# A change to a kernel

A Trainium2 kernel in Tile. Each change is traced through the code before it is run; then its result is given, and at the end why.

## The inputs

The reference program's inputs, by name, type and shape:

~~~text
x: float32 [16, 128, 1024]
ctx_4096: float32 [16, 128, 1024]
mask_SxS2_bk0: bool [128, 128]
L0_xattn_w_q: float32 [1024, 1024]
L0_xattn_w_k: float32 [256, 1024]
L0_xattn_w_v: float32 [256, 1024]
L0_xattn_w_out: float32 [1024, 1024]
L0_ffn_w12: float32 [2048, 1024]
L0_ffn_b12: float32 [2048]
L0_ffn_w3: float32 [1024, 1024]
L0_ffn_b3: float32 [1024]
~~~

## The kernel

This version passes the check below. Lines that stand in the diff are not repeated here, as marked.

~~~python
from collections import deque
from contextlib import ExitStack
import concourse.bass as bass
import concourse.tile as tile
from concourse import mybir
from concourse.bass import ds, ts
from concourse.masks import make_identity
from concourse._compat import with_exitstack
F32 = mybir.dt.float32
U8 = mybir.dt.uint8
AF = mybir.ActivationFunctionType
ALU = mybir.AluOpType
AX = mybir.AxisListType
PSUM = bass.MemoryType.PSUM
P = 128
D = 1024
KC = D // P
HC = KC // 2
B = 16
S = 128
G = 8
GH = 2
GL = 4
HPG = 4
DH = 32
KV = G * DH
BLK = 4
NBLK = B // BLK
TOK = BLK * S
QSCALE = 1.0 / DH**0.5
# ... lines 31 to 38 stand in the diff
    def add(self, *gens):
        self.work.extend(gens)
    def run(self, cost):
        self.debt += cost
        while self.work and self.debt > 0:
            try:
                self.debt -= next(self.work[0])
            except StopIteration:
                self.work.popleft()
        if not self.work:
            self.debt = 0.0
    def finish(self):
        while self.work:
            self.run(1e9)
@with_exitstack
def xattn_ffn_kernel(
    ctx: ExitStack,
    tc: tile.TileContext,
    x: bass.AP,
    xT: bass.AP,
    ctxT: bass.AP,
    mask: bass.AP,
    wkv: bass.AP,
    wq: bass.AP,
    wo: bass.AP,
    w12: bass.AP,
    b12: bass.AP,
    w3: bass.AP,
    b3: bass.AP,
    out: bass.AP,
):
# ... lines 70 to 86 stand in the diff
    nc.gpsimd.memset(fmin, FMIN)
    eps = const.tile([P, 1], F32, tag="eps", name="eps")
    nc.gpsimd.memset(eps, EPS)
# ... lines 90 to 96 stand in the diff
        for i, (lhsT, rhs) in enumerate(pairs):
            nc.tensor.matmul(
                ps, lhsT, rhs, start=start and i == 0, stop=stop and i == len(pairs) - 1,
                skip_group_check=True,
            )
            yield cost
    def mean_var(xt, dst, name):
        st = small.tile([P, 2, nc.vector.BN_STATS_DIM], F32, tag="st", name=f"st_{name}")
        for h in range(2):
            nc.vector.bn_stats(st[:, h, :], xt[:, ts(h, 512)])
        mv = small.tile([P, 2], F32, tag="mv", name=f"mv_{name}")
        nc.vector.bn_aggr(mv, st)
        nc.vector.tensor_copy(dst, mv)
    def inv_std(mr):
        nc.scalar.activation(mr[:, 1, :], mr[:, 1, :], AF.Sqrt, bias=eps)
# ... lines 112 to 167 stand in the diff
        inv_std(mr)
        there = tc.dram_tile([2, BLK, P], F32, name=f"mr_dram_{b}")
        nc.sync.dma_start(there.rearrange("k t p -> p k t"), mr)
        blk["mrb"] = []
        for k in range(2):
            t = temp([TOK], f"mrb_{b}_{k}")
            nc.sync.dma_start(t, there[k].rearrange("t p -> (t p)").partition_broadcast(P))
# ... lines 175 to 181 stand in the diff
        blk = blocks[b]
        mr = blk["mr"]
        inv_std(mr)
        n = 2 * BLK
        pt = bank(f"mrt_{b}")
        nc.tensor.transpose(pt[:n, :P], mr.rearrange("p k t -> p (k t)"), ident)
        rows = temp([P], f"rows_{b}")[:n]
        nc.vector.tensor_copy(rows, pt[:n, :P])
        blk["mrb"] = []
        for k in range(2):
            ps = bank(f"mrp_{b}_{k}")
            for t in range(BLK):
                nc.tensor.matmul(ps[:, ts(t, P)], pick[:, k * BLK + t, :], rows, start=True, stop=True)
            tt = temp([TOK], f"mrb_{b}_{k}")
            nc.scalar.copy(tt, ps)
# ... lines 197 to 213 stand in the diff
        nc.vector.tensor_copy(blocks[b]["V"][:, t, :], ps[:, :KV])
    def keys(b):
        key_value(b)
        for c in range(GH):
            ps = bank(f"pk_{b}_{c}")
            yield from chain(ps, [key_pair(b, c, k) for k in range(KC)])
            put_keys(b, c, ps)
            norm(b, c)
        for t in range(BLK):
            ps = bank(f"pv_{b}_{t}")
            yield from chain(ps[:, :KV], [value_pair(b, t, k) for k in range(KC)], cost=0.48)
            put_values(b, t, ps)
            norm(b, 2 + t)
        norm(b, 6)
        norm(b, 7)
# ... lines 229 to 235 stand in the diff
                nc.tensor.matmul(pk[c], *key_pair(0, c, k), **ends)
            for t in range(BLK):
                nc.tensor.matmul(pv[t][:, :KV], *value_pair(0, t, k), **ends)
        for c in range(GH):
            put_keys(0, c, pk[c])
# ... lines 241 to 255 stand in the diff
                if 2 <= c < 6:
                    stats(b + 1, c - 2)
                if c == 6:
# ... lines 259 to 265 stand in the diff
                            nc.tensor.matmul(pq[i], *query_pair(0, i, k), start=k == 0, stop=k == KC - 1)
                            yield 0.87
                put_queries(b, c, pq[c])
                continue
            ps = bank(f"pq_{b}_{c}")
            yield from chain(ps, [query_pair(b, c, k) for k in range(KC)])
            put_queries(b, c, ps)
    OT, spilled = {}, {}
# ... lines 274 to 285 stand in the diff
        for gl in range(GL):
            nc.vector.copy_predicated(
                ps[gl],
                drop.unsqueeze(1).to_broadcast([P, HPG, S]),
                fmin.unsqueeze(1).to_broadcast([P, HPG, S]),
            )
            nmax = small.tile([P, HPG], F32, tag="nmax", name=f"nmax_{bt}_{gh}_{gl}")
            nc.vector.tensor_reduce(nmax, ps[gl], AX.X, ALU.max, negate=True)
            p = temp([HPG, S], f"p_{bt}_{gh}_{gl}")
            total = small.tile([P, HPG], F32, tag="sum", name=f"sum_{bt}_{gh}_{gl}")
            for j in range(HPG):
                nc.scalar.activation(
                    p[:, j, :], ps[gl][:, j, :], AF.Exp, bias=nmax[:, j : j + 1],
                    accum_out=total[:, j : j + 1],
                )
            inv = small.tile([P, HPG], F32, tag="inv", name=f"inv_{bt}_{gh}_{gl}")
            nc.vector.reciprocal(inv, total)
            nc.gpsimd.tensor_mul(p, p, inv.unsqueeze(2).to_broadcast([P, HPG, S]))
            numbers.append(p)
        return numbers
    def flip(bt, gh, gl, p):
        pt = bank(f"pt_{bt}_{gh}_{gl}").rearrange("p (h k) -> p h k", h=HPG)
        for j in range(HPG):
            nc.tensor.transpose(pt[:, j, :], p[:, j, :], ident)
        pT = temp([HPG, S], f"pT_{bt}_{gh}_{gl}")
# ... lines 311 to 355 stand in the diff
    after = {}
# ... lines 357 to 413 stand in the diff
        left_O(0)
        yield 0.0
    stream = Stream()
    pick = make_pick()
    first_keys()
    for t in range(BLK):
        stats(0, t)
    spread_by_PE(0, pick)
    load_ctx(1)
    stream.add(queries(0))
    stream.finish()
    pending = None
    EARLY = 4
    for b in range(NBLK):
        if b + 1 < NBLK:
            stream.add(keys(b + 1))
            if b + 2 == NBLK:
                stream.add(load_wo())
            stream.add(queries(b + 1))
# ... lines 433 to 439 stand in the diff
            if b + 2 < NBLK and i == 4:
                load_ctx(b + 2)
            p = scores(b, bt, gh)
            stream.run(share * 0.4)
            pTs = []
            for gl in range(GL):
                if pending is not None:
                    pb, pbt, pgh, pp = pending
                    pTs.append(flip(pbt, pgh, gl, pp[gl]))
                stream.run(share * 0.15)
            if pending is not None:
                values(pb, pbt, pgh, pTs)
            pending = (b, bt, gh, p)
        if b + 1 < NBLK:
            stream.finish()
    pb, pbt, pgh, pp = pending
    stream.run(9.0)
    pTs = []
    for gl in range(GL):
        pTs.append(flip(pbt, pgh, gl, pp[gl]))
# ... lines 460 to 573 stand in the diff
    from concourse.bass_utils import run_bass_kernel_spmd
    a = {k: np.asarray(v) for k, v in inputs.items()}
    wq, wo = a["L0_xattn_w_q"], a["L0_xattn_w_out"]
# ... lines 577 to 583 stand in the diff
    ins = {
        "x": a["x"],
# ... lines 586 to 595 stand in the diff
    }
    nc = bacc.Bacc("TRN2", target_bir_lowering=False, num_devices=1)
    arrays, args = {}, []
    for name, v in ins.items():
        v = np.ascontiguousarray(v)
        arrays[f"in_{name}_dram"] = v
        args.append(
            nc.dram_tensor(f"in_{name}_dram", v.shape, mybir.dt.from_np(v.dtype), kind="ExternalInput").ap()
        )
    args.append(nc.dram_tensor("out_0_dram", (B, S, D), F32, kind="ExternalOutput").ap())
    with tile.TileContext(nc) as tc:
        xattn_ffn_kernel(tc, *args)
    r = run_bass_kernel_spmd(nc, [arrays], core_ids=[0])
    return r.results[0]["out_0_dram"]
~~~

## The check

Each version is built for the chip and then run in the instruction-level simulator with its race detector on. The run must end, and the outputs must be finite and agree with the reference within bounds. A version can fail by a data race, a semaphore race, a deadlock, NaN or inf, wrong values, a read of memory that it has not written, or a refusal by the build. The simulator fills memory that was never written with NaN and refuses most reads of bytes that still belong to an earlier tile. Tile gives a tile its slot at its first write; tiles of one tag take their slots in the order in which the code first writes them, while other ready work may be reordered; a deadlock over slots is found when the kernel is built.

## Change 1, to the kernel above

~~~diff
--- before.py
+++ after.py
@@ -31,8 +31,34 @@
 FMIN = -3.4028234663852886e38
 EPS = 1e-5
 M = 1024
-NSLOT = 22
-NTMP = 13
+NUNIT = 43
+NTMP = 16
+LEFT = [
+    (6, "-", 7), (8, "+", 10), (13, "+", 15), (4, "+", 5), (0, "+", 19), (2, "+", 6), (21, "-", 7),
+    (9, "+", 11), (23, "+", 22), (1, "+", 20), (2, "+", 10), (8, "+", 26), (7, "+", 18), (19, "-", 27),
+    (12, "+", 13), (0, "+", 4), (28, "-", 31), (3, "+", 23), (14, "+", 21), (30, "+", 34), (8, "+", 30),
+    (1, "+", 33), (3, "-", 36), (11, "+", 38), (7, "+", 15), (8, "+", 12), (14, "-", 18), (26, "+", 42),
+]
+LEFT_DUE = [0, 1, 3, 4, 4, 5, 5, 6, 6, 7, 9, 9, 10, 13, 14, 16, 16, 17, 18, 18, 19, 20, 21, 21, 22, 24, 25, 25]
+RIGHT = [
+    (5, "+", 7), (0, "-", 1), (9, "-", 2), (7, "-", 6), (5, "+", 11), (4, "-", 12), (9, "-", 4), (2, "-", 0),
+    (8, "-", 15), (11, "-", 3), (2, "+", 17), (5, "+", 14), (0, "-", 4), (3, "-", 7), (21, "-", 20),
+    (6, "-", 15), (3, "+", 10), (1, "-", 21),
+]
+PRODUCTS = [
+    (16, 5, 3, 22), (17, 4, 1, 24), (0, 1, 4, 21), (18, 8, 7, 18), (20, 10, 4, 13), (22, 12, 6, 19),
+    (24, 11, 3, 11), (25, 2, 12, 0), (21, 13, 6, 10), (27, 14, 2, 23), (28, 16, 10, 14), (9, 18, 1, 4),
+    (26, 19, 9, 16), (29, 9, 2, 9), (30, 20, 8, 17), (3, 6, 5, 20), (32, 15, 0, 25), (33, 17, 5, 15),
+    (35, 4, 11, None), (36, 22, 8, 12), (37, 3, 5, 1), (39, 21, 8, 8), (40, 23, 11, 6), (5, 24, 0, 3),
+    (41, 25, 7, None), (43, 5, 7, 7),
+]
+NEGATIVE = {23, 13, 11, 9, 8}
+TERMS = {
+    16: [(23, 1)], 14: [(18, -1)], 11: [(19, 1)], 10: [(14, 1)], 9: [(13, -1), (24, -1)], 8: [(15, -1)],
+    7: [(12, 1), (16, -1)], 6: [(10, -1), (17, 1)], 5: [(8, 1), (11, -1), (16, 1)], 4: [(8, 1)],
+    3: [(13, 1), (14, 1), (22, 1)], 2: [(9, -1), (10, 1), (25, 1)], 1: [(11, 1), (21, 1)], 0: [(9, 1), (20, 1)],
+}
+NBLOCK, NPROD, LEAD = 8, 26, 10
 class Stream:
     def __init__(self):
         self.work, self.debt = deque(), 0.0
@@ -70,17 +96,16 @@
     nc = tc.nc
     ctx.enter_context(tc.manual_schedule(engines={mybir.EngineType.PE}))
     const = ctx.enter_context(tc.tile_pool(name="const", bufs=1))
-    slots = ctx.enter_context(tc.tile_pool(name="slots", bufs=NSLOT))
+    units = ctx.enter_context(tc.tile_pool(name="units", bufs=NUNIT))
     temps = ctx.enter_context(tc.tile_pool(name="temps", bufs=NTMP))
     small = ctx.enter_context(tc.tile_pool(name="small", bufs=8))
-    ps_s = ctx.enter_context(tc.tile_pool(name="ps_s", bufs=4, space=PSUM))
-    ps_g = ctx.enter_context(tc.tile_pool(name="ps_g", bufs=4, space=PSUM))
-    def slot(shape, name):
-        return slots.tile([P, *shape], F32, tag="slot", name=name)
+    psum = ctx.enter_context(tc.tile_pool(name="psum", bufs=8, space=PSUM))
+    def unit(shape, name):
+        return units.tile([P, *shape], F32, tag="unit", name=name)
     def temp(shape, name):
         return temps.tile([P, *shape], F32, tag="tmp", name=name)
-    def bank(name, pool=ps_g):
-        return pool.tile([P, 512], F32, tag="ps", name=name)
+    def bank(name):
+        return psum.tile([P, 512], F32, tag="ps", name=name)
     ident = const.tile([P, P], F32, tag="ident", name="ident")
     make_identity(nc, ident)
     fmin = const.tile([P, 1], F32, tag="fmin", name="fmin")
@@ -90,7 +115,7 @@
     drop = const.tile([P, S], U8, tag="drop", name="drop")
     b12_sb = const.tile([P, 2 * KC], F32, tag="b12", name="b12_sb")
     def load(src, shape, name):
-        t = slot(shape, name)
+        t = unit(shape, name)
         nc.sync.dma_start(t, src)
         return t
     def chain(ps, pairs, cost=0.87, start=True, stop=True):
@@ -112,56 +137,124 @@
         nc.vector.reciprocal(mr[:, 1, :], mr[:, 1, :])
     def weight_sums(Bs, name, eng):
         (B11, B12), (B21, B22) = Bs
-        T1, T2, T4 = (slot([HC, 512], f"{name}_T{i}") for i in (1, 2, 4))
-        eng.tensor_sub(T1, B12, B11)
-        eng.tensor_sub(T2, B22, T1)
-        eng.tensor_sub(B12, B22, B12)
-        eng.tensor_sub(T4, B21, T2)
+        T1, T2, T4 = ([unit([2, 512], f"{name}_T{i}_{h}") for h in range(2)] for i in (1, 2, 4))
+        for t, a, b in ((T1, B12, B11), (T2, B22, T1), (B12, B22, B12), (T4, B21, T2)):
+            for h in range(2):
+                eng.tensor_sub(t[h], a[h], b[h])
         return {1: B11, 2: B21, 3: B22, 4: T4, 5: T1, 6: T2, 7: B12}
     def left_sums(As, name, eng):
         (A11, A12), (A21, A22) = As
-        Sm = slot([4, HC, P], f"{name}_S")
-        S1, S2, S3, S4 = (Sm[:, i] for i in range(4))
+        Sm = [unit([2, HC, P], f"{name}_S{i}") for i in range(2)]
+        S1, S2, S3, S4 = Sm[0][:, 0], Sm[0][:, 1], Sm[1][:, 0], Sm[1][:, 1]
         eng.tensor_add(S1, A21, A22)
         eng.tensor_sub(S2, S1, A11)
         eng.tensor_sub(S3, A11, A21)
         eng.tensor_sub(S4, A12, S2)
         return {1: A11, 2: A12, 3: S4, 4: A22, 5: S1, 6: S2, 7: S3}
     def product(A, R, i):
-        return [(A[i][:, c, :], R[i][:, c, :]) for c in range(HC)]
-    def seven(A, R, name, pool, done):
-        b1 = bank(f"{name}_b1", pool)
+        return [(A[i][:, c, :], R[i][c // 2][:, c % 2, :]) for c in range(HC)]
+    def seven(A, R, name, done):
+        b1 = bank(f"{name}_b1")
         yield from chain(b1, product(A, R, 1), stop=False)
         p1 = temp([512], f"{name}_p1")
         nc.scalar.copy(p1, b1)
-        b6 = bank(f"{name}_b6", pool)
+        b6 = bank(f"{name}_b6")
         yield from chain(b6, product(A, R, 6))
         u1 = temp([512], f"{name}_u1")
         nc.vector.tensor_add(u1, b6, p1)
-        b5 = bank(f"{name}_b5", pool)
+        b5 = bank(f"{name}_b5")
         yield from chain(b5, product(A, R, 5), stop=False)
         u3 = temp([512], f"{name}_u3")
         nc.vector.tensor_add(u3, b5, u1)
         yield from chain(b1, product(A, R, 2), start=False)
         done((0, 0), None, b1)
-        b7 = bank(f"{name}_b7", pool)
+        b7 = bank(f"{name}_b7")
         yield from chain(b7, product(A, R, 7), stop=False)
         done((1, 1), u3, b7)
         yield from chain(b5, product(A, R, 3), start=False)
         done((0, 1), u1, b5)
         yield from chain(b7, product(A, R, 4), start=False)
         done((1, 0), u1, b7)
+    def put(eng, out, a, op, b):
+        (eng.tensor_add if op == "+" else eng.tensor_sub)(out, a, b)
+    def right_sums(Bs, name):
+        R = list(Bs)
+        for a, op, b in RIGHT:
+            t = unit([2, 512], f"{name}_R{len(R)}")
+            put(nc.vector, t, R[a], op, R[b])
+            R.append(t)
+        return R
+    class Left:
+        def __init__(self, blocks, name):
+            self.v, self.name = list(blocks), name
+        def advance(self, due):
+            while (i := len(self.v) - 16) < len(LEFT) and LEFT_DUE[i] <= due:
+                if i % 4 == 0:
+                    self.group = unit([4, 2, P], f"{self.name}_L{i // 4}")
+                a, op, b = LEFT[i]
+                t = self.group[:, i % 4]
+                put(nc.gpsimd, t, self.v[a], op, self.v[b])
+                self.v.append(t)
+    def bilinear(A, R, name, hook, finish=None, direct=None):
+        sign = {n: -1 if n in NEGATIVE else 1 for _, _, _, n in PRODUCTS if n is not None}
+        left = {n: len(TERMS.get(n, ())) + (n in sign) for n in {*sign, *TERMS}}
+        banks, have = {}, {}
+        def term(n, t, s, psum=False, own=False):
+            left[n] -= 1
+            if direct is not None and n < NBLOCK:
+                direct(n, t, s, psum, left[n] == 0)
+                return
+            if n not in have:
+                have[n] = (t, s, own)
+                return
+            (a, sa, keep), b, sb = have.pop(n), t, s
+            out = a if keep else temp([512], f"{name}_n{n}")
+            if sa == sb:
+                nc.vector.tensor_add(out, b, a)
+            elif sa > 0:
+                nc.vector.tensor_sub(out, a, b)
+            else:
+                nc.vector.tensor_sub(out, b, a)
+            have[n] = (out, sa if sa == sb else 1, True)
+            if left[n] == 0:
+                value(n, *have.pop(n)[:2])
+        def value(n, t, s):
+            if n < NBLOCK:
+                finish(n, t)
+            for m, terms in TERMS.items():
+                for k, e in terms:
+                    if k == n:
+                        term(m, t, s * e)
+        def evict(n, ps):
+            if n in TERMS and (n in have or (direct is not None and n < NBLOCK)):
+                term(n, ps, sign[n], psum=True)
+                return
+            t = temp([512], f"{name}_c{n}")
+            nc.scalar.copy(t, ps)
+            if n in TERMS:
+                term(n, t, sign[n], own=True)
+            else:
+                value(n, t, sign[n])
+        for i, (l, r, k, n) in enumerate(PRODUCTS):
+            start = k not in banks
+            if start:
+                banks[k] = bank(f"{name}_b{k}")
+            stop = not any(k == p[2] for p in PRODUCTS[i + 1 :])
+            yield from chain(banks[k], [(A.v[l][:, c, :], R[r][:, c, :]) for c in range(2)], start=start, stop=stop)
+            if n is not None and (n in TERMS or any(n == m for t in TERMS.values() for m, _ in t)):
+                evict(n, banks[k])
+            hook(i)
     blocks = [{} for _ in range(NBLK)]
     def load_ctx(b):
-        blocks[b]["ctx"] = [load(ctxT[b, h], [HC, TOK], f"ctx_{b}_{h}") for h in range(2)]
+        blocks[b]["ctx"] = [load(ctxT[b, q // 2][:, ts(q % 2, 2), :], [2, TOK], f"ctx_{b}_{q}") for q in range(4)]
     def load_x(b):
         blk = blocks[b]
-        blk["xs"] = [load(x[ds(4 * b + 2 * i, 2)].rearrange("t p d -> p t d"), [2, D], f"xs_{b}_{i}") for i in range(2)]
-        blk["xT"] = [load(xT[b, h], [HC, TOK], f"xT_{b}_{h}") for h in range(2)]
+        blk["xs"] = [load(x[BLK * b + t], [D], f"xs_{b}_{t}") for t in range(BLK)]
+        blk["xT"] = [load(xT[b, q // 2][:, ts(q % 2, 2), :], [2, TOK], f"xT_{b}_{q}") for q in range(4)]
         blk["mr"] = small.tile([P, 2, BLK], F32, tag="mra", name=f"mr_a{b}")
     def stats(b, t):
         blk = blocks[b]
-        mean_var(blk["xs"][t // 2][:, t % 2, :], blk["mr"][:, :, t], f"a{b}_{t}")
+        mean_var(blk["xs"][t], blk["mr"][:, :, t], f"a{b}_{t}")
     def spread(b):
         blk = blocks[b]
         mr = blk["mr"]
@@ -175,7 +268,7 @@
             blk["mrb"].append(t)
     def make_pick():
         n = 2 * BLK
-        pick = slot([n, P], "pick")[:n]
+        pick = unit([n, P], "pick")[:n]
         nc.vector.tensor_copy(pick, ident[:n, :n].unsqueeze(2).to_broadcast([n, n, P]))
         return pick
     def spread_by_PE(b, pick):
@@ -197,17 +290,16 @@
             blk["mrb"].append(tt)
     def norm(b, k):
         blk = blocks[b]
-        t = blk["xT"][k // HC][:, k % HC, :]
+        t = blk["xT"][k // 2][:, k % 2, :]
         nc.vector.tensor_sub(t, t, blk["mrb"][0])
         nc.vector.tensor_mul(t, t, blk["mrb"][1])
     def key_value(b):
         blk = blocks[b]
-        kv = slot([2, 2, TOK], f"kv_{b}")
-        blk["KT"], blk["V"] = kv[:, 0], kv[:, 1].rearrange("p a (t v) -> p (a t) v", t=2)
+        blk["KT"], blk["V"] = unit([GH, TOK], f"K_{b}"), unit([BLK, KV], f"V_{b}")
     def key_pair(b, c, k):
-        return wkv_sb[k // HC][:, k % HC, ts(c, P)], blocks[b]["ctx"][k // HC][:, k % HC, :]
+        return wkv_sb[k // 2][:, k % 2, ts(c, P)], blocks[b]["ctx"][k // 2][:, k % 2, :]
     def value_pair(b, t, k):
-        return blocks[b]["ctx"][k // HC][:, k % HC, ts(t, S)], wkv_sb[k // HC][:, k % HC, KV:]
+        return blocks[b]["ctx"][k // 2][:, k % 2, ts(t, S)], wkv_sb[k // 2][:, k % 2, KV:]
     def put_keys(b, c, ps):
         nc.scalar.activation(blocks[b]["KT"][:, c, :], ps, AF.Copy, scale=QSCALE)
     def put_values(b, t, ps):
@@ -229,7 +321,7 @@
     def first_keys():
         key_value(0)
         pk = [bank(f"pk_0_{c}") for c in range(GH)]
-        pv = [bank(f"pv_0_{t}", ps_s) for t in range(BLK)]
+        pv = [bank(f"pv_0_{t}") for t in range(BLK)]
         for k in range(KC):
             ends = {"start": k == 0, "stop": k == KC - 1}
             for c in range(GH):
@@ -241,15 +333,15 @@
         for t in range(BLK):
             put_values(0, t, pv[t])
     def query_pair(b, c, k):
-        return wq_sb[c // HC][k // HC][:, k % HC, ts(c % HC, P)], blocks[b]["xT"][k // HC][:, k % HC, :]
+        return wq_sb[c // HC][k // 2][:, k % 2, ts(c % HC, P)], blocks[b]["xT"][k // 2][:, k % 2, :]
     def put_queries(b, c, ps):
-        nc.scalar.copy(blocks[b]["QT"][c // HPG][:, c % HPG, :], ps)
+        nc.scalar.copy(blocks[b]["QT"][c // 2][:, c % 2, :], ps)
     def queries(b):
         blk = blocks[b]
         blk["QT"] = []
         for c in range(KC):
-            if c % HPG == 0:
-                blk["QT"].append(slot([HPG, TOK], f"QT_{b}_{c // HPG}"))
+            if c % 2 == 0:
+                blk["QT"].append(unit([2, TOK], f"QT_{b}_{c // 2}"))
             if b + 1 < NBLK:
                 if c == 1:
                     load_x(b + 1)
@@ -259,7 +351,7 @@
                     spread(b + 1)
             if b == 0 and c < HPG:
                 if c == 0:
-                    pq = [bank(f"pq_0_{i}", ps_s) for i in range(HPG)]
+                    pq = [bank(f"pq_0_{i}") for i in range(HPG)]
                     for k in range(KC):
                         norm(0, k)
                         for i in range(HPG):
@@ -274,12 +366,12 @@
     def scores(b, bt, gh):
         blk = blocks[b]
         toks = ts(bt % BLK, S)
-        ps = [bank(f"s_{bt}_{gh}_{gl}", ps_s).rearrange("p (h k) -> p h k", h=HPG) for gl in range(GL)]
+        ps = [bank(f"s_{bt}_{gh}_{gl}").rearrange("p (h k) -> p h k", h=HPG) for gl in range(GL)]
         for j in range(HPG):
             for gl in range(GL):
                 rows = ds(gl * DH, DH)
                 nc.tensor.matmul(
-                    ps[gl][:, j, :], blk["QT"][gh][rows, j, toks], blk["KT"][rows, gh, toks],
+                    ps[gl][:, j, :], blk["QT"][gh * 2 + j // 2][rows, j % 2, toks], blk["KT"][rows, gh, toks],
                     start=True, stop=True,
                 )
         numbers = []
@@ -311,45 +403,46 @@
         nc.vector.tensor_copy(pT, pt)
         return pT
     def values(b, bt, gh, pTs):
-        if bt % 2 == 0 and gh == 0:
-            OT[bt // 2] = slot([2, KC, S], f"OT_{bt // 2}")
+        if gh == 0:
+            OT[bt] = unit([KC, S], f"OT_{bt}")
         o = bank(f"o_{bt}_{gh}").rearrange("p (h k) -> p h k", h=HPG)
         for gl in range(GL):
             nc.tensor.matmul(
                 o[ds(gl * DH, DH), :, :], blocks[b]["V"][:, bt % BLK, ts(gh * GL + gl, DH)], pTs[gl],
                 start=True, stop=True,
             )
-        nc.scalar.copy(OT[bt // 2][:, bt % 2, ts(gh, HPG), :], o)
-        if bt % 2 == 1 and gh == GH - 1 and b + 1 < NBLK:
-            r = bt // 2
-            spilled[r] = tc.dram_tile([P, 2, KC, S], F32, name=f"OT_dram_{r}")
-            nc.sync.dma_start(spilled[r], OT.pop(r))
+        nc.scalar.copy(OT[bt][:, ts(gh, HPG), :], o)
+        if gh == GH - 1 and b + 1 < NBLK:
+            spilled[bt] = tc.dram_tile([P, KC, S], F32, name=f"OT_dram_{bt}")
+            nc.sync.dma_start(spilled[bt], OT.pop(bt))
     x1_dram, xn_dram, xnT = {}, {}, {}
     def load_wo():
-        wo_sb.extend([load(wo[h, j], [HC, 512], f"wo_{h}_{j}") for j in range(2)] for h in range(2))
+        wo_sb.extend(
+            [[load(wo[2 * h + i, j], [2, 512], f"wo_{h}_{j}_{i}") for i in range(2)] for j in range(2)] for h in range(2)
+        )
         yield 0.0
     def load_pair(r):
-        if r in spilled:
-            OT[r] = load(spilled[r], [2, KC, S], f"OTr_{r}")
-        xp = load(x[ds(2 * r, 2)].rearrange("t p d -> p t d"), [2, D], f"xp_{r}")
-        pair_in[r] = xp
+        for t in (2 * r, 2 * r + 1):
+            if t in spilled:
+                OT[t] = load(spilled[t], [KC, S], f"OTr_{t}")
+        pair_in[r] = [load(x[t], [D], f"xp_{t}") for t in (2 * r, 2 * r + 1)]
     pair_in, left_in = {}, {}
     def left_O(r):
-        A = OT.pop(r)
-        left_in[r] = left_sums([[A[:, t, ts(h, HC), :] for h in range(2)] for t in range(2)], f"O{r}", nc.gpsimd)
+        A = [OT.pop(t) for t in (2 * r, 2 * r + 1)]
+        left_in[r] = left_sums([[A[t][:, ts(h, HC), :] for h in range(2)] for t in range(2)], f"O{r}", nc.gpsimd)
     def into(xp):
         def done(rc, s, ps):
-            part = xp[:, rc[0], ts(rc[1], 512)]
+            part = xp[rc[0]][:, ts(rc[1], 512)]
             if s is not None:
                 nc.gpsimd.tensor_add(part, part, s)
             nc.vector.tensor_add(part, part, ps)
         return done
-    def O_round(r, pool, last):
+    def O_round(r):
         R = wo_R[0]
         xp = pair_in.pop(r)
         if r + 1 < B // 2:
             load_pair(r + 1)
-        yield from seven(left_in.pop(r), R, f"O{r}", pool, into(xp))
+        yield from seven(left_in.pop(r), R, f"O{r}", into(xp))
         if r + 1 < B // 2:
             left_O(r + 1)
         after[r] = xp
@@ -357,57 +450,66 @@
     def settle(r):
         xp = after.pop(r)
         mr = small.tile([P, 2, 2], F32, tag="mrf", name=f"mr_f{r}")
-        for t in range(2):
-            mean_var(xp[:, t, :], mr[:, :, t], f"f{r}_{t}")
+        for i in range(2):
+            mean_var(xp[i], mr[:, :, i], f"f{r}_{i}")
         inv_std(mr)
-        xn = slot([2, D], f"xn_{r}")
-        for t in range(2):
+        for i in range(2):
+            t = 2 * r + i
+            xn = unit([D], f"xn_{t}")
             nc.vector.tensor_scalar(
-                xn[:, t, :], xp[:, t, :], mr[:, 0, t : t + 1], mr[:, 1, t : t + 1], ALU.subtract, ALU.mult,
+                xn, xp[i], mr[:, 0, i : i + 1], mr[:, 1, i : i + 1], ALU.subtract, ALU.mult,
             )
-        nc.gpsimd.tensor_add(xp, xp, b3_sb.unsqueeze(1).to_broadcast([P, 2, D]))
-        x1_dram[r] = tc.dram_tile([P, 2, D], F32, name=f"x1_dram_{r}")
-        nc.sync.dma_start(x1_dram[r], xp)
-        if r < B // 4:
-            xn_in[r] = xn
+            nc.gpsimd.tensor_add(xp[i], xp[i], b3_sb)
+            x1_dram[t] = tc.dram_tile([P, D], F32, name=f"x1_dram_{t}")
+            nc.sync.dma_start(x1_dram[t], xp[i])
+            if t < B // 2:
+                xn_in[t] = xn
+            else:
+                xn_dram[t] = tc.dram_tile([P, D], F32, name=f"xn_dram_{t}")
+                nc.sync.dma_start(xn_dram[t], xn)
+    xn_in = {}
+    def turn(t):
+        T, i = divmod(t, B // 2)
+        half, j = divmod(i, BLK)
+        if T == 0:
+            if j == 0:
+                for q in range(4):
+                    xnT[q, half] = unit([2, 512], f"xnT_{q}_{half}")
+            xn = xn_in.pop(t)
         else:
-            xn_dram[r] = tc.dram_tile([P, 2, D], F32, name=f"xn_dram_{r}")
-            nc.sync.dma_start(xn_dram[r], xn)
-    xn_in = {}
-    def turn(r, pool):
-        b, half = divmod(r // 2, 2)
-        if r not in xn_in:
-            xn_in[r] = load(xn_dram[r], [2, D], f"xnr_{r}")
-        if r % 4 == 0:
-            xnT[b] = [[None, None], [None, None]]
-        if r % 2 == 0:
-            for h in range(2):
-                xnT[b][h][half] = slot([HC, 512], f"xnT_{b}_{h}_{half}")
-        xn = xn_in.pop(r)
-        for t in range(2):
-            for h in range(2):
-                pt = bank(f"xt_{r}_{t}_{h}", pool).rearrange("p (c k) -> p c k", c=HC)
-                for c in range(HC):
-                    nc.tensor.transpose(pt[:, c, :], xn[:, t, ts(h * HC + c, P)], ident)
-                    yield 0.17
-                dst = xnT[b][h][half][:, :, ts(2 * (r % 2) + t, P)]
-                if h == 0:
-                    nc.vector.tensor_copy(dst, pt)
+            if j == 0:
+                xnT_dram[half] = tc.dram_tile([KC, P, 512], F32, name=f"xnT_dram_{half}")
+            xn = load(xn_dram[t], [D], f"xnr_{t}")
+            turned = unit([KC, P], f"xt_{t}")
+        for h in range(2):
+            pt = bank(f"xt_{t}_{h}").rearrange("p (c k) -> p c k", c=HC)
+            for c in range(HC):
+                nc.tensor.transpose(pt[:, c, :], xn[:, ts(h * HC + c, P)], ident)
+                yield 0.17
+            if T == 1:
+                nc.scalar.copy(turned[:, ts(h, HC), :], pt)
+                continue
+            for i in range(2):
+                dst, src = xnT[2 * h + i, half][:, :, ts(j, P)], pt[:, ts(i, 2), :]
+                if i == 0:
+                    nc.vector.tensor_copy(dst, src)
                 else:
-                    nc.scalar.copy(dst, pt)
-    wkv_sb = [slot([HC, 512], f"wkv_{h}") for h in range(2)]
-    blocks[0]["ctx"] = [slot([HC, TOK], f"ctx_0_{h}") for h in range(2)]
-    for h in range(2):
-        for k in range(HC):
-            nc.sync.dma_start(wkv_sb[h][:, k, :], wkv[h][:, k, :])
-            nc.scalar.dma_start(blocks[0]["ctx"][h][:, k, :], ctxT[0, h][:, k, :])
+                    nc.scalar.copy(dst, src)
+        if T == 1:
+            nc.sync.dma_start(xnT_dram[half].rearrange("k p t -> p k t")[:, :, ts(j, P)], turned)
+    xnT_dram = {}
+    wkv_sb = [unit([2, 512], f"wkv_{q}") for q in range(4)]
+    blocks[0]["ctx"] = [unit([2, TOK], f"ctx_0_{q}") for q in range(4)]
+    for q in range(4):
+        for k in range(2):
+            nc.sync.dma_start(wkv_sb[q][:, k, :], wkv[q, 0][:, k, :])
+            nc.scalar.dma_start(blocks[0]["ctx"][q][:, k, :], ctxT[0, q // 2][:, 2 * (q % 2) + k, :])
     load_x(0)
-    wq_sb = [[load(wq[i, h], [HC, 512], f"wq_{i}_{h}") for h in range(2)] for i in range(2)]
+    wq_sb = [[load(wq[q, i], [2, 512], f"wq_{i}_{q}") for q in range(4)] for i in range(2)]
     nc.sync.dma_start(b12_sb, b12)
     nc.sync.dma_start(drop, mask)
     nc.vector.tensor_scalar(drop, drop, 0.0, None, ALU.is_equal)
     wo_sb, wo_R = [], []
-    pools = (ps_g, ps_s)
     def sums_wo():
         wo_R.append(weight_sums(wo_sb, "wo", nc.vector))
         load_pair(0)
@@ -433,7 +535,7 @@
             share = 86.0 / 8
         else:
             stream.add(sums_wo())
-            stream.add(*(O_round(r, ps_g, False) for r in range(EARLY)))
+            stream.add(*(O_round(r) for r in range(EARLY)))
             share = (24.4 * EARLY - 20.0) / 8
         for i in range(BLK * GH):
             bt, gh = b * BLK + i // GH, i % GH
@@ -460,114 +562,102 @@
         stream.run(2.5)
     stream.finish()
     values(pb, pbt, pgh, pTs)
-    w12_in, w12_A = {}, {}
-    def load_w12(T, m):
-        w12_in[T, m] = load(w12[m], [4, HC, P], f"w12_{T}_{m}")
-    def sums_w12(T, m):
-        t = w12_in.pop((T, m))
-        w12_A[T, m] = left_sums([[t[:, 2 * a + h] for h in range(2)] for a in range(2)], f"w12_{T}_{m}", nc.gpsimd)
-    b3_sb = slot([D], "b3_sb")
+    hT_dram = {}
+    raw, A, x1_in = {}, {}, {}
+    NF = 8
+    NR = NF + 4
+    def load_left(k):
+        if k < NF:
+            raw[k] = [load(w12[k % 4, q], [4, 2, P], f"w12_{k}_{q}") for q in range(4)]
+            v = [raw[k][q][:, i] for i in range(4) for q in range(4)]
+        else:
+            src = hT_dram[k - NF]
+            raw[k] = [load(src[ds(2 * q, 2)].rearrange("c p t -> p c t"), [2, 512], f"h_{k}_{q}") for q in range(4)]
+            v = [raw[k][q][:, :, ts(i, P)] for i in range(4) for q in range(4)]
+        A[k] = Left(v, f"A{k}")
+    def load_x1(k):
+        x1_in[k] = [load(x1_dram[4 * (k - NF) + i], [D], f"x1_{k}_{i}") for i in range(4)]
+    def gated(k):
+        T, j = divmod(k, 4)
+        gate, held = {}, {}
+        def finish(n, t):
+            i, c = divmod(n, 2)
+            m = 2 * j + i // 2
+            if i % 2 == 0:
+                bg = b12_sb[:, m : m + 1]
+                sg = temp([512], f"sg_{k}_{n}")
+                nc.scalar.activation(sg, t, AF.Sigmoid, bias=bg)
+                nc.vector.scalar_tensor_tensor(sg, t, bg, sg, ALU.add, ALU.mult)
+                gate[m, c] = sg
+            else:
+                held[m, c] = t
+            if (m, c) in gate and (m, c) in held:
+                g = gate[m, c]
+                nc.vector.scalar_tensor_tensor(g, held[m, c], b12_sb[:, KC + m : KC + m + 1], g, ALU.add, ALU.mult)
+                nc.sync.dma_start(hT_dram[2 * T + c][m], g)
+        return {"finish": finish}
+    def summed(k):
+        xp = x1_in.pop(k)
+        def direct(n, t, s, in_psum, last):
+            i, c = divmod(n, 2)
+            part = xp[i][:, ts(c, 512)]
+            put(nc.vector if in_psum else nc.gpsimd, part, part, "+" if s > 0 else "-", t)
+            if last:
+                nc.sync.dma_start(out[4 * (k - NF) + i][:, ts(c, 512)], part)
+        return {"direct": direct}
+    def FFN(k, R):
+        if k < NF and k % 4 == 0:
+            for c in range(2):
+                hT_dram[2 * (k // 4) + c] = tc.dram_tile([KC, P, 512], F32, name=f"hT_dram_{k // 4}_{c}")
+        def hook(i):
+            A[k].advance(i + LEAD)
+            if k + 1 < NR:
+                if i == 8:
+                    load_left(k + 1)
+                if i == 14 and k + 1 >= NF:
+                    load_x1(k + 1)
+                if i > 8:
+                    A[k + 1].advance(i + LEAD - NPROD)
+        yield from bilinear(A[k], R, f"F{k}", hook, **(gated(k) if k < NF else summed(k)))
+    b3_sb = unit([D], "b3_sb")
     nc.sync.dma_start(b3_sb, b3.partition_broadcast(P))
     for r in range(EARLY):
         settle(r)
     for r in range(EARLY, B // 2):
-        if r == 6:
-            load_w12(0, 0)
-            load_w12(0, 1)
-        stream.add(O_round(r, pools[r % 2], True))
+        stream.add(O_round(r))
         if r < 7:
             for i in ((0,), (1, 2), (3,))[r - EARLY]:
                 stream.run(8.0)
-                stream.work.appendleft(turn(i, pools[(r + 1) % 2]))
+                stream.work.appendleft(turn(2 * i + 1))
+                stream.work.appendleft(turn(2 * i))
         else:
-            R = weight_sums(xnT.pop(0), "xnT0", nc.vector)
-            sums_w12(0, 0)
+            load_left(0)
+            R = right_sums([xnT[q, c] for q in range(4) for c in range(2)], "xnT0")
+            A[0].advance(LEAD - 2)
         stream.finish()
         settle(r)
-    hT = {}
-    def gated(T, m):
-        bg, bv = b12_sb[:, m : m + 1], b12_sb[:, KC + m : KC + m + 1]
-        gate = {}
-        def sigmoid(c, ps, src):
-            sg = temp([512], f"sg_{T}_{m}_{c}")
-            nc.scalar.activation(sg, src, AF.Sigmoid, bias=bg)
-            nc.vector.scalar_tensor_tensor(sg, src, bg, sg, ALU.add, ALU.mult)
-            gate[c] = sg
-        def done(rc, s, ps):
-            r, c = rc
-            src = ps
-            if s is not None:
-                src = temp([512], f"c_{T}_{m}_{r}_{c}")
-                nc.vector.tensor_add(src, ps, s)
-            if r == 0:
-                sigmoid(c, ps, src)
-            else:
-                held[c] = src
-            if c in gate and c in held:
-                nc.vector.scalar_tensor_tensor(
-                    hT[T][m // HC][c][:, m % HC, :], held[c], bv, gate[c], ALU.add, ALU.mult,
-                )
-        held = {}
-        return done
-    def FFN1(T, R):
-        hT[T] = [[None, None], [None, None]]
-        for m in range(KC):
-            if m % HC == 0:
-                for c in range(2):
-                    hT[T][m // HC][c] = slot([HC, 512], f"hT_{T}_{m // HC}_{c}")
-            if m + 2 < KC:
-                load_w12(T, m + 2)
-            if m + 1 < KC:
-                sums_w12(T, m + 1)
-            yield from seven(w12_A.pop((T, m)), R, f"F{T}_{m}", pools[m % 2], gated(T, m))
-    def left_h(T, u):
-        h = hT[T]
-        left_in[T, u] = left_sums([[h[k][c][:, :, ts(u, P)] for k in range(2)] for c in range(2)], f"h{T}_{u}", nc.gpsimd)
-    def load_x1(T, u):
-        xp = slot([2, D], f"x1_{T}_{u}")
-        for c in range(2):
-            t = 8 * T + 4 * c + u
-            nc.sync.dma_start(xp[:, c, :], x1_dram[t // 2][:, t % 2, :])
-        pair_in[T, u] = xp
-    def FFN2(T, u, pool):
-        xp = pair_in.pop((T, u))
-        if u + 1 < 4:
-            load_x1(T, u + 1)
-            left_h(T, u + 1)
-        put = into(xp)
-        def done(rc, s, ps):
-            put(rc, s, ps)
-            r, c = rc
-            nc.sync.dma_start(out[8 * T + 4 * r + u][:, ts(c, 512)], xp[:, r, ts(c, 512)])
-        yield from seven(left_in.pop((T, u)), w3_R, f"y{T}_{u}", pool, done)
-    for T in range(2):
-        stream.add(FFN1(T, R))
-        if T == 0:
-            stream.run(24.0)
-            w3_sb = [[load(w3[h, j], [HC, 512], f"w3_{h}_{j}") for j in range(2)] for h in range(2)]
-            stream.run(24.0)
-            w3_R = weight_sums(w3_sb, "w3", nc.vector)
+    for k in range(NR):
+        now = R
+        if k == 3:
+            now, R = R, right_sums(
+                [
+                    load(xnT_dram[c][ds(2 * q, 2)].rearrange("k p t -> p k t"), [2, 512], f"xnTr_{q}_{c}")
+                    for q in range(4) for c in range(2)
+                ],
+                "xnT1",
+            )
+        if k == 7:
+            now, R = R, right_sums([load(w3[q, j], [2, 512], f"w3_{q}_{j}") for q in range(4) for j in range(2)], "w3")
+        stream.add(FFN(k, now))
+        if k in (1, 2):
+            for t in range(4 * k + 4, 4 * k + 8):
+                stream.run(8.0)
+                stream.work.appendleft(turn(t))
         stream.finish()
-        load_x1(T, 0)
-        left_h(T, 0)
-        for u in range(4):
-            stream.add(FFN2(T, u, pools[u % 2]))
-            if T == 0:
-                if u < 2:
-                    stream.run(6.0)
-                    for r in (4 + 2 * u, 5 + 2 * u):
-                        stream.work.appendleft(turn(r, pools[(u + 1) % 2]))
-                        stream.run(12.0)
-                if u == 3:
-                    R = weight_sums(xnT.pop(1), "xnT1", nc.vector)
-                    load_w12(1, 0)
-                    load_w12(1, 1)
-                    sums_w12(1, 0)
-            stream.finish()
 def _blocks(wT):
     import numpy as np
     k, n = wT.shape
-    return np.ascontiguousarray(wT.reshape(2, HC, P, n // 512, 512).transpose(0, 3, 2, 1, 4))
+    return np.ascontiguousarray(wT.reshape(4, 2, P, n // 512, 512).transpose(0, 3, 2, 1, 4))
 def kernel(**inputs):
     import numpy as np
     import concourse.bacc as bacc
@@ -577,7 +667,7 @@
     wq = wq.reshape(GH, GL, HPG, DH, D).transpose(0, 2, 1, 3, 4).reshape(D, D)
     wo = wo.reshape(D, GH, GL, HPG, DH).transpose(0, 1, 3, 2, 4).reshape(D, D)
     wkv = np.concatenate([a["L0_xattn_w_k"], a["L0_xattn_w_v"]], axis=0)
-    w12 = a["L0_ffn_w12"].reshape(2, KC, P, 2, HC, P).transpose(1, 5, 0, 3, 4, 2)
+    w12 = a["L0_ffn_w12"].reshape(2, 4, 2, P, 4, 2, P).transpose(1, 4, 6, 2, 0, 5, 3)
     xT, ctxT = (
         a[n].reshape(NBLK, TOK, 2, HC, P).transpose(0, 2, 4, 3, 1) for n in ("x", "ctx_4096")
     )
@@ -586,10 +676,10 @@
         "xT": xT,
         "ctxT": ctxT,
         "mask": a["mask_SxS2_bk0"],
-        "wkv": _blocks(wkv.T)[:, 0],
-        "wq": _blocks(wq.T).transpose(1, 0, 2, 3, 4),
+        "wkv": _blocks(wkv.T),
+        "wq": _blocks(wq.T),
         "wo": _blocks(wo.T),
-        "w12": w12.reshape(KC, P, 4, HC, P),
+        "w12": w12.reshape(4, 4, P, 4, 2, P),
         "b12": a["L0_ffn_b12"].reshape(2 * KC, P).T,
         "w3": _blocks(a["L0_ffn_w3"].T),
         "b3": a["L0_ffn_b3"],
~~~

### Trace

1. Hunks in order.
- Constants: NUNIT 43, NTMP 16; tables LEFT (28), LEFT_DUE, RIGHT (18), PRODUCTS (26), NEGATIVE, TERMS.
- Pools: `units` replaces `slots`, and one 8-buffer PSUM pool replaces two of 4.
- `weight_sums`, `left_sums`, `product` and `seven` move to 4 KiB units. New `right_sums`, `Left` and `bilinear`.
- Loads of ctx, x, xT, wkv, wq and wo are split into units; Q, K, V and OT are re-cut.
- `settle` and `turn` work per batch; `xnT_dram` is new.
- FFN: 12 rounds (`NR = NF + 4`) through `bilinear`; `hT_dram` is new. The host layouts of w12, wkv, wq, wo and w3 change.

2. Does SBUF hold it? Units such as [2,512], [4,2,P], [D] and [KC,S] are 4096 B each: 43 × 4096 = 176128. Temps: 16 × 2048 = 32768. Small: seven tags, `st` 64 B and six at 32 B once padded, 256 × 8 = 2048. Const: 512+32+32+128+64 = 768. The sum is 211712, below about 208 KiB. PSUM is 8 tiles of one bank, exactly 8 banks.

3. Are the w12 indices right? The transpose gives [j, q, pk, s, g, c, pout], and the reshape merges s,g to i = 2s+g. `gated` uses m = 2*j + i // 2 and treats i % 2 == 0 as the gate, which matches. `v` is ordered 4i+q and R is 2q+c, so n = 2i+c is a 4x4 by 4x2 product. For w3, `_blocks` gives [4, n/512, P, 2, 512], and `w3[q, j]` is [P,2,512].

4. Do tokens agree in the second layer? `hT_dram[2 * T + c]` holds batches 8T+4c onward, and `summed` uses 4*(k-NF)+i. Those are the same batches.

5. Are left sums present before their product? Before FFN(0), advance(8) is called; for later rounds the previous hook 25 calls advance(25+10-26 = 9). Product 0 needs v16, due 0. Hook i advances to i+10, ahead of product i+1. Product 25 needs v43, due 25, issued by hook 15. Present.

6. PSUM within `bilinear`: keys in order are 3,1,4,7,4,6,3,12,6,2,10,1,9,2,8,5,0,5,11,8,5,8,11,0,7,7. At product 18 the open ones are 7,8,5,0,11, so five banks. Closed by 8 banks. Intermediate evictions read a bank between chains; the hardware permits a synchronised read of a partial sum, as the Trainium skill's PSUM page states.

7. Units around r = 7: `load_left(0)` and `right_sums` are written before O_round(7) runs. Could O_round(7) be blocked? With r = 7, both `if r + 1 < B // 2` branches are off, so it first-writes no unit. It finishes, frees the 14 wo_R units, its inputs and then xp after settle. Later requests can be met.

8. Units in an ordinary round, k = 1 into 2. Which R entries stay live? Product r values are 5,4,1,8,10,12,11,2,13,14,16,18,19,9,20,6,15,17,4,22,3,21,23,24,25,5. Distinct: 24 of 26; R0 and R7 serve only sums and are freed once those finish. Left: 4 raw + 7 groups for k, then 4 raw + 3 groups for k+1. The total is 24+11+7 = 42, at most 43.

9. The round k = 3. The code is `now, R = R, right_sums([load(xnT_dram[c]...) ...], "xnT1")`, and only after that `stream.add(FFN(k, now))` and `stream.finish()`. The new 8 loads and 18 sums are therefore first-written, in code order, before any unit that FFN(3) writes. Can they all get slots while old R is still needed?

10. State at that point. Old R holds 24. raw[3] holds 4, loaded by FFN(2) hook 8. A[3] was advanced to 9: LEFT_DUE entries ≤ 9 are 0,1,3,4,4,5,5,6,6,7,9,9, twelve entries, so groups 0 to 2. That is 31 held and 12 free. New R0..R11 fit.

11. FFN(3) can run products 0..9 with l = 16,17,0,18,20,22,24,25,21,27, all in raw or groups 0-2. These release old R 1,2,8,10,11,12,13,14. R4 and R5 stay, for products 18 and 25. Old R left: 3,4,5,6,9,15..25, sixteen.

12. Product 10 is (28,16,10,14). v28 is LEFT index 12, where `i % 4 == 0` makes a new `self.group = unit(...)`, group 3. Its due is 10, so it is written by FFN(3) hook 0, behind all 26 new R tiles in tag "unit".

13. Can raw or groups 0-2 be freed first? v28 = v7+v18 reads group 0; v33 = v3+v23 reads group 1; v43 = v26+v42 reads group 2. Raw q0..q3 are still wanted for v0, v9 (product 11), v14 and v7. None is free. Held: 16+4+3 = 23, so 20 are left for new R.

14. New R0..R19 take those 20. R20 is RIGHT index 12, (0,"-",4), and needs a 21st slot with R0 still its operand. R0's last use is this sum, and R7's last is index 13 (3,"-",7). The rest of R1..R19 are read by FFN(4), later on PE. Nothing can free a slot: R20 waits for old R, old R waits for product 10, product 10 waits for group 3, and group 3 waits behind R20..R25. That is a cycle. Even with R20 placed, 24 slots are needed by R25.

15. Could PE go past product 10? `manual_schedule` is set for PE, and the matmul's chain follows code order. Products 11 onward also come after it. The round k = 7 repeats the pattern with the w3 loads.

16. Remaining places. `turn` for t 8..15 completes in k = 1,2, before the reads of `xnT_dram` at k = 3. The correctness of the bilinear coefficients was not fully expanded; it would matter only after a build. Attention, with 8 shared banks, needs 4 score banks plus flips, and `pk` 2 plus `pv` 4 fit.

17. Ranking: the slot cycle at k = 3 arises whatever the timing, because it rests on counts and on first-write order, and it would be met while building. A wrong coefficient would show only later. The forecast is a deadlock over the "unit" slots, short by one at R20.

Verdict before the run: it deadlocks (chance of passing: 12 in 100).

### Result

The version deadlocked.

~~~text
DeadlockException: Deadlock detected!
Tile xnT1_R20_5953 (needed by I-5954, InstTensorTensor from kernel.py::179) is waiting for a slot of tag 'unit' of pool 'units' (bufs=43); all of that tag's slots are held by A3_L0_5850, A3_L1_5874, A3_L2_5896, w12_3_0_5747, w12_3_1_5749, w12_3_2_5751, w12_3_3_5753, xnT0_R15_5094, xnT0_R16_5096, xnT0_R17_5098, xnT0_R18_5100, xnT0_R19_5102, xnT0_R20_5104, xnT0_R21_5106, xnT0_R22_5108, xnT0_R23_5110, xnT0_R24_5112, xnT0_R25_5114, xnT0_R9_5082, xnT1_R10_5933, xnT1_R11_5935, xnT1_R12_5937, xnT1_R13_5939, xnT1_R14_5941, xnT1_R15_5943, xnT1_R16_5945, xnT1_R17_5947, xnT1_R18_5949, xnT1_R19_5951, xnT1 [cut]
If the tiles on a line above must be live at the same time, raise bufs= for their tag or give some of them another tag.
  line 696, in kernel: with tile.TileContext(nc) as tc:
~~~

## Trying a fix

Steps 9 to 14 found it: `xnT1_R20` is the 21st new unit, with 16 old R entries, `w12_3_0` to `w12_3_3` and `A3_L0` to `A3_L2` held (bufs=43). The repair writes FFN(3)'s units before the new R; `k == 7` gets the same order.

~~~diff
--- before.py
+++ after.py
@@ -638,7 +638,12 @@
         settle(r)
     for k in range(NR):
-        now = R
+        stream.add(FFN(k, R))
+        if k in (1, 2):
+            for t in range(4 * k + 4, 4 * k + 8):
+                stream.run(8.0)
+                stream.work.appendleft(turn(t))
+        stream.finish()
         if k == 3:
-            now, R = R, right_sums(
+            R = right_sums(
                 [
                     load(xnT_dram[c][ds(2 * q, 2)].rearrange("k p t -> p k t"), [2, 512], f"xnTr_{q}_{c}")
@@ -648,11 +653,5 @@
             )
         if k == 7:
-            now, R = R, right_sums([load(w3[q, j], [2, 512], f"w3_{q}_{j}") for q in range(4) for j in range(2)], "w3")
-        stream.add(FFN(k, now))
-        if k in (1, 2):
-            for t in range(4 * k + 4, 4 * k + 8):
-                stream.run(8.0)
-                stream.work.appendleft(turn(t))
-        stream.finish()
+            R = right_sums([load(w3[q, j], [2, 512], f"w3_{q}_{j}") for q in range(4) for j in range(2)], "w3")
 def _blocks(wT):
     import numpy as np
~~~

Each FFN round now writes all its units before the new R, so it ends and frees the old R. New R then needs 7+26=33 units after round 3 and 11+26=37 after round 7. Round 8 is tight: 24 R, 11 left, 4 `x1` and 4 next raw make exactly 43, after which it can finish without `x1_9`. No space is added. The unexpanded bilinear coefficients remain the main risk of a hidden fault. Chance of passing: 77 in 100.

The patched version passed the check.

The run confirms that the deadlock is gone and that outputs agree within bounds; the patched version was not run on a chip. The patch cures the fault for the check. It gives up writing the new R ahead of rounds 3 and 7. No further place shows the slip.

## Why change 1 failed

The deciding rule comes with the check: tiles of one tag are first written in code order, so a waiting tile also holds back every later tile of its tag, even one whose round would free slots.

Before the change, the `xnT1` sums were also written ahead of a round that had yet to run, `FFN2(0, 3)`. With `u + 1 < 4` false, that round first-writes no slot, so it could finish and free its inputs.

On a chip. The build stops while the instructions are being ordered, so no program exists and nothing reaches a chip.

The trace in hindsight. Steps 9 to 14 decided it, and the first run bears out their count. Step 8 is incomplete: its total of 42 leaves out the two units, `xnr_{t}` and `xt_{t}`, that each `turn` takes in rounds 1 and 2. With them the sum is 44, above 43, if all were live at once; but the patched version passed with these calls in place. The repeat at k = 7 named in step 15 was never reached in a failing run; the patched version moves both rounds, so its pass does not show what k = 7 alone would have done. Step 16 left the bilinear coefficients unexpanded. The patch changes no entry of `LEFT`, `RIGHT`, `PRODUCTS` or `TERMS`, so the pass of the patched version in the simulator supports those tables as change 1 wrote them.

To carry over. When the code writes a whole replacement set in a shared tag ahead of the round that consumes the old set, count the slots still held at the point where that round itself first needs a new tile of the tag. Add the slots that the replacement set still holds once it is written, and that new tile, and compare the sum with `bufs`. A steady-state total that fits does not cover the changeover.
